# A change to a kernel

A Trainium2 kernel in raw Bass. Each change is traced through the code before it is run; then its result is given, and at the end why.

## The inputs

The reference program's inputs, by name, type and shape:

~~~text
L0_attn_a_x: float32 [8, 512, 128]
L0_attn_a_time_maa_x: float32 [128]
L0_attn_a_time_maa_w: float32 [128]
L0_attn_a_time_maa_k: float32 [128]
L0_attn_a_time_maa_v: float32 [128]
L0_attn_a_time_maa_r: float32 [128]
L0_attn_a_time_maa_g: float32 [128]
L0_attn_a_time_maa_w1: float32 [128, 160]
L0_attn_a_time_maa_w2: float32 [5, 32, 128]
L0_attn_a_time_decay: float32 [128]
L0_attn_a_time_decay_w1: float32 [128, 64]
L0_attn_a_time_decay_w2: float32 [64, 128]
L0_attn_a_time_faaaa: float32 [16, 8]
L0_attn_a_W_r: float32 [128, 128]
L0_attn_a_W_k: float32 [128, 128]
L0_attn_a_W_v: float32 [128, 128]
L0_attn_a_W_g: float32 [128, 128]
L0_attn_a_W_o: float32 [128, 128]
L0_attn_a_ln_gamma: float32 [128]
L0_attn_a_ln_beta: float32 [128]
L0_attn_b_Wq: float32 [128, 128]
L0_attn_b_Wk: float32 [128, 128]
L0_attn_b_Wv: float32 [128, 128]
L0_attn_b_Wo: float32 [128, 128]
L0_attn_b_Wqp: float32 [128, 128]
L0_attn_b_Wkp: float32 [128, 128]
L0_attn_b_lambda_raw: float32 [16]
L0_ffn_router_w: float32 [8, 128]
L0_ffn_w1: float32 [8, 256, 128]
L0_ffn_w2: float32 [8, 128, 256]
~~~

## The kernel

This version passes the check below. Parts that the changes do not touch are left out, as marked.

~~~python
from contextlib import ExitStack
import numpy as np
import concourse.bass as bass
from concourse import mybir
ALU = mybir.AluOpType
ACT = mybir.ActivationFunctionType
F32 = mybir.dt.float32
F32R = mybir.dt.float32r
BF16 = mybir.dt.bfloat16
AX_X = mybir.AxisListType.X
P = 128
NB = 8
T = 512
TC = T // P
NT = NB * TC
C = 128
H = 16
HD = C // H
# ... lines 19 to 28 left out
def constants():
    rows = np.arange(P)
    head_of_channel, head_of_column = rows // HD, rows % H
# ... lines 32 to 35 left out
    sel[:, 64 + P:64 + 2 * P] = (head_of_column[:, None] == head_of_column[None, :]) / HD
    sel[:, 64 + 2 * P:64 + 3 * P] = (head_of_channel[:, None] == head_of_channel[None, :]) / HD
# ... lines 38 to 46 left out
def layout(inputs):
# ... lines 48 to 50 left out
    by_column = np.arange(P).reshape(H, HD).T.reshape(P)
# ... lines 52 to 59 left out
    out = {
# ... lines 61 to 65 left out
        "columns": np.stack([
# ... lines 67 to 70 left out
        "lambda_raw": np.repeat(t["lambda_raw"], HD)[:, None],
# ... lines 72 to 76 left out
class Loaded:
# ... lines 78 to 81 left out
    def load(self, sp, *sources):
        for tile, source in zip(self.tiles, sources):
            sp.dma_start(tile[:, 0:source.shape[1]], source).then_inc(self.landed, 16)
# ... lines 85 to 95 left out
def load(nc, aps, rows, mixing, experts, attention):
    EARLY = 2 * T
    x, ident, codes, sel = rows.x, rows.ident, rows.codes, aps["selections"]
    with nc.Block() as block:
        @block.sync
        def _(sp):
            sp.dma_start(x[:, 0:EARLY], aps["x"][:, 0:EARLY]).then_inc(rows.loaded, 16)
            sp.dma_start(ident[:], aps["ident"]).then_inc(rows.loaded, 16)
            mixing.load(sp, aps["rwkv_weights"], aps["columns"], sel[:, 0:64 + 3 * P], sel[:, 64 + 3 * P:64 + 7 * P])
            sp.dma_start(x[:, EARLY:], aps["x"][:, EARLY:]).then_inc(rows.rest_loaded, 16)
            sp.dma_start(codes[:], aps["codes"]).then_inc(rows.rest_loaded, 16)
            experts.load(sp, aps["router"], aps["w1"], aps["w2"])
            attention.load(sp, aps["attn_weights"], sel[:, 64 + 2 * P:64 + 3 * P], sel[:, 64 + 7 * P:64 + 8 * P],
# ... lines 109 to 121 left out
        self.engine, self.order, self.start, self.each, self.n = engine, order, call * each, each, 0
# ... lines 123 to 128 left out
class Norm:
# ... lines 130 to 144 left out
    def on_vector(self, v, b, wait_free=None):
        self.statistics(v, b)
        self.scale(v, b, wait_free)
    def statistics(self, v, b):
        nc, step = self.nc, Steps(v, self.order, b, 3)
        for t in range(TC):
            last = nc.vector.bn_stats(self.stats[:, t, :], self.x[:, bass.ds(b * T + t * P, P)])
        step(last)
        even, odd = self.stats[:, :, 0:3], self.stats[:, :, 3:6]
        nc.vector.tensor_tensor(self.sums[:], even, odd, ALU.add)
        step(nc.vector.tensor_tensor(self.gap[:], even[:, :, 1], odd[:, :, 1], ALU.subtract))
        nc.vector.tensor_scalar(self.mean[:], self.sums[:, :, 1], 0.5, None, ALU.mult)
        nc.vector.scalar_tensor_tensor(self.gap_square[:], self.gap[:], 0.25, self.gap[:], ALU.mult, ALU.mult)
        step(nc.vector.tensor_scalar(self.inner[:], self.sums[:, :, 2], 1.0 / C, LN_EPS, ALU.mult, ALU.add))
        nc.vector.tensor_tensor(self.var_eps[:], self.inner[:], self.gap_square[:],
                                ALU.add).then_inc(self.variance_ready, 1)
        step.done()
# ... lines 162 to 174 left out
def rwkv_phase(nc, x, ident, minus_half, rest_loaded, started, loads):
    J = HD
# ... lines 177 to 180 left out
    with ExitStack() as ctx:
# ... lines 182 to 185 left out
        def sem(name):
            return ctx.enter_context(nc.semaphore(f"rwkv_{name}"))
# ... lines 188 to 194 left out
        norm = Norm(nc, sb, sem, x, minus_half, started)
# ... lines 196 to 253 left out
        def _(pe):
# ... lines 255 to 257 left out
            def turn(b):
                pe.wait_ge(norm.normed, b + 1)
                for t in range(TC):
                    last = nc.tensor.transpose(ps_t[:, t * P:(t + 1) * P], norm.xn[:, t * P:(t + 1) * P], ident[:])
# ... lines 262 to 452 left out
        def _(pool):
# ... lines 454 to 467 left out
            def chunk(b, s, first=False, late=False, last=False):
                for n in range(J):
# ... lines 470 to 472 left out
                    if n == 5 and not (late or last):
                        norm.on_pool(pool, b + 2)
            norm.on_pool(pool, 0)
            norm.on_pool(pool, 1)
# ... lines 477 to 486 left out
        def _(v):
# ... lines 488 to 491 left out
            norm.on_vector(v, 0)
# ... lines 493 to 552 left out
            def chunk(b, s, first=False, late=False, last=False):
                for n in range(J):
# ... lines 555 to 567 left out
                    if n == 4 and not (late or last):
                        norm.statistics(v, b + 2)
                    if n == 7 and not (late or last):
                        norm.scale(v, b + 2)
            norm.on_vector(v, 1, (turned, 1))
            for slot in range(J):
                front(0, 0, slot, first=True)
            v.wait_ge(rest_loaded, 32)
            chunk(0, 0, first=True)
            with v.Fori(0, NB // 2 - 2) as i:
                chunk(i * 2 + 1, 1)
                chunk(i * 2 + 2, 0)
            chunk(NB - 3, 1)
            chunk(NB - 2, 0, late=True)
            chunk(NB - 1, 1, last=True)
            for slot in range(J):
                tail(NB - 1, 1, slot)
def attention_phase(nc, x, ident, minus_half, started, loads):
    UH = H // 2
    FR = 24
    ROWS = 3 * FR
    PIECES = 12
    SCALE = HD ** -0.5
    WIDTH = [2 * P, 2 * P, 3 * P, 4 * P]
    PLACE = {0: (0, 4 * P), 1: (4 * P, 3 * P), 3: (7 * P, P), 2: (8 * P, 2 * P)}
    PT = 10 * P
    FRONT = ["turn", "q", "k", "qp", "kp", "msq", "msk"]
    NEXT = ["v", "M0a"]
    BEFORE = ["E3", "FT", "FW"]
    MID = ["v", "M0b", "E3", "FT", "M1a", "FW", "E0", "turn", "q", "M1b", "k", "qp", "E1", "kp",
           "M0a", "E2", "msq", "msk"]
    ORDERS = {
        "start": FRONT[:5] + ["v"] + FRONT[5:],
        "start1": FRONT,
        "start2": ["M0a"],
        "first": [n for n in MID if n not in BEFORE],
        "mid": MID,
        "late": [n for n in MID if n not in FRONT],
        "last": [n for n in MID if n not in FRONT + NEXT],
        "end": BEFORE,
    }
    n_of = {kind: len(order) for kind, order in ORDERS.items()}
    n_begin = n_of["start"] + n_of["start1"] + n_of["start2"]
    def turn_of(kind, b, name):
        place = ORDERS[kind].index(name)
        if kind in ("start", "start1", "start2"):
            return place + {"start": 0, "start1": n_of["start"], "start2": n_of["start"] + n_of["start1"]}[kind]
        if kind == "first":
            return n_begin + place
        if kind in ("mid", "late"):
            return (b - 1) * len(MID) + n_begin + n_of["first"] + place
        before_last = n_begin + n_of["first"] + (NB - 3) * len(MID) + n_of["late"]
        return before_last + place + (n_of["last"] if kind == "end" else 0)
    with ExitStack() as ctx:
        def sb(name, shape, dt=F32):
            return ctx.enter_context(nc.sbuf_tensor(f"attn_{name}", shape, dt))
        def ps(name, shape, dt=F32):
            return ctx.enter_context(nc.psum_tensor(f"attn_{name}", list(shape), dt))
        def sem(name):
            return ctx.enter_context(nc.semaphore(f"attn_{name}"))
        scratch = [[nc.dram_tensor(f"attn_scratch{s}{side}", (6, HD, H, T), F32, kind="Internal").ap()
                    for side in range(2)] for s in range(2)]
        w, mean_head, mask_f32, col = loads.tiles
        W_Q, W_K, W_QP, W_KP, W_V, W_O = (n * P for n in range(6))
        mask = sb("mask", [P, P], BF16)
        ident_b = sb("ident_b", [P, P], BF16)
        norm = Norm(nc, sb, sem, x, minus_half, started)
        xT = sb("xT", [P, T])
        value = [sb(f"value{s}", [P, 3, T]) for s in range(2)]
        parts = [sb(f"parts{s}", [P, 6, T], F32R) for s in range(2)]
        amp = [sb(f"amp{s}", [P, T]) for s in range(2)]
        tmp = [sb(f"tmp{s}", [P, T]) for s in range(2)]
        stack = [[sb(f"stack{s}{q}", [ROWS + 2, UH, T], F32R) for q in range(2)] for s in range(2)]
        v_ones = sb("v_ones", [P, 2, TC, H, 32])
        probs = sb("probs", [P, 2, 4, PT])
        maxima = sb("maxima", [P, TC, UH])
        neg_max = [sb(f"neg_max{half}", [4, 2, T], F32R) for half in range(2)]
        o_rows = sb("o_rows", [P, T])
        inv = sb("inv", [P, TC * 4])
        o_norm = sb("o_norm", [P, TC, C])
        oT = sb("oT", [P, T])
        ps_h = [ps(f"ps_h{s}", [P, 2 * T]) for s in range(2)]
        ps_g = [ps(f"ps_g{s}", [P, T]) for s in range(2)]
# ... lines 651 to 656 stand in the diff
        dve_feature = sem("dve_feature")
        pool_feature = sem("pool_feature")
        kept = sem("kept")
        stacked = [[sem(f"stacked{q}{half}") for half in range(2)] for q in range(2)]
        neg_max_high = sem("neg_max_high")
        neg_max_landed = [sem("neg_max_landed0"), sem("neg_max_landed1")]
        g_done = sem("g_done")
        g_free = sem("g_free")
        h_done = sem("h_done")
        exp_done = sem("exp_done")
        masked = sem("masked")
        av_done = sem("av_done")
        o_ready = sem("o_ready")
        inv_ready = sem("inv_ready")
        pool_passed, sp_passed = sem("pool_passed"), sem("sp_passed")
        NA, NV, NP = 14, 10, 8
        KEPT = 12 * 16
        STACK = 6 * 16
        block = ctx.enter_context(nc.Block())
        def keep_parts(sp, s):
            for side in range(2):
                for part in range(6):
                    sp.dma_start(scratch[s][side][part].rearrange("d h t -> h d t"),
                                 parts[side][:, part, :].bitcast(F32)).then_inc(kept, 16)
        def stack_heads(sp, s, q, half):
            for side in range(2):
                for a, low in enumerate(((0, 0, 1), (0, 1, 0))[side]):
                    sp.dma_start(stack[side][q][FR * a:FR * (a + 1), 4 * half:4 * half + 4, :].bitcast(F32),
                                 scratch[s][side].rearrange("x d h t -> (x d) h t")[
                                     FR * low:FR * (low + 1), q * UH + 4 * half:q * UH + 4 * half + 4, :]).then_inc(
                                         stacked[q][half], 16)
        @block.sync
        def _(sp):
            sp.wait_ge(dve_feature, NV)
# ... lines 691 to 696 stand in the diff
            def body(b, s):
                wait_apart(sp, dve_feature, (b + 2) * NV, sp_passed)
                wait_apart(sp, pool_feature, (b + 2) * NP, sp_passed)
                for q in range(2):
                    for half in range(2):
                        wait_apart(sp, stacked[q][half], (b + 1) * STACK, sp_passed)
                keep_parts(sp, 1 - s)
                wait_apart(sp, kept, (b + 2) * KEPT, sp_passed)
                for q in range(2):
                    for half in range(2):
                        wait_apart(sp, h_done, (b * 2 + q) * PIECES + 6 * half + 6, sp_passed)
                        stack_heads(sp, 1 - s, q, half)
            body(0, 0)
            with sp.Fori(0, NB // 2 - 1) as i:
                body(i * 2 + 1, 1)
                body(i * 2 + 2, 0)
        @block.tensor
        def _(pe):
            mm = nc.tensor.matmul
            loads.wait(pe)
            pe.wait_ge(prepared, 1)
            def use(kind, b, name):
                n = turn_of(kind, b, name)
                if not isinstance(n, int) or n > 0:
                    pe.wait_ge(f_free, n)
            def front(kind, b, name):
                use(kind, b - 1 if name == "v" else b - 2, name)
                if name == "turn":
                    pe.wait_ge(norm.normed, b + 1)
                    for t in range(TC):
                        last = nc.tensor.transpose(ps_f[:, t * P:(t + 1) * P], norm.xn[:, t * P:(t + 1) * P], ident[:])
                elif name == "v":
                    for t in range(TC):
                        last = mm(ps_f[:, t * P:(t + 1) * P], xT[:, t * P:(t + 1) * P], w[:, W_V:W_V + P],
                                  start=True, stop=True)
                elif name in ("msq", "msk"):
                    s = name == "msk"
                    pe.wait_ge(pool_feature, b * NP + 1 + s)
                    last = mm(ps_f[:], mean_head[:], tmp[s][:], start=True, stop=True)
                else:
                    at = {"q": W_Q, "k": W_K, "qp": W_QP, "kp": W_KP}[name]
                    last = mm(ps_f[:], w[:, at:at + P], xT[:], start=True, stop=True)
                last.then_inc(f_done, 1)
            def scores_for_maximum(b, q, h, tiles, first):
                u = b * 2 + q
                if h % 4 == 0 and tiles[0] == 0:
                    pe.wait_ge(stacked[q][h // 4], (b + 1) * STACK)
                for t in tiles:
                    n = h * TC + t
                    if not (first and n < 2):
                        pe.wait_ge(g_free, u * UH * TC + n - 1)
                    out, width = ps_g[n % 2], WIDTH[t]
                    mm(out[:, 0:width], stack[0][q][0:ROWS, h, t * P:(t + 1) * P], stack[1][q][0:ROWS, h, 0:width],
                       start=True, stop=False)
                    mm(out[:, t * P:(t + 1) * P], ident_b[:], mask[:], start=False, stop=True).then_inc(g_done, 1)
            def turn_maxima(kind, b, name, u):
                half = name.endswith("b")
                pe.wait_ge(g_free, u * UH * TC + (half + 1) * 4 * TC)
                use(kind, b, name)
                for t in range(TC):
                    last = mm(ps_f[0:4, t * P:(t + 1) * P], maxima[:, t, 4 * half:4 * half + 4], ident[:],
                              start=True, stop=True)
                last.then_inc(f_done, 1)
            def scores(b, q, p, piece, first):
                u = b * 2 + q
                if p % 2 == 0 and piece == 0:
                    pe.wait_ge(neg_max_landed[p // 2], (u + 1) * 32)
                def tile(out, h, j):
                    return mm(out, stack[1][q][0:ROWS + 2, h, j * P:(j + 1) * P],
                              stack[0][q][0:ROWS + 2, h, j * P:T], start=True, stop=True)
                n = 3 * p + piece
                if not (first and n < 2):
                    pe.wait_ge(exp_done, u * PIECES + n - 1)
                out = ps_h[n % 2]
                if piece < 2:
                    h = 2 * p + piece
                    for j in (0, 1, 3):
                        at, width = PLACE[j]
                        last = tile(out[:, at:at + width], h, j)
                else:
# ... lines 777 to 780 left out
            def weigh_values(b, s, g, first, tiles):
# ... lines 782 to 785 left out
                for j in tiles:
                    at, width = PLACE[j]
                    for hh in range(4):
                        last = mm(ps_o[32 * hh:32 * hh + 32, j * P:T], v_ones[:, s, j, 4 * g + hh, :],
# ... lines 790 to 883 left out
        def _(act):
# ... lines 885 to 887 left out
            def front(kind, b, s, name):
# ... lines 889 to 894 left out
                elif name == "v":
                    fn(v_ones[:, s, :, :, 0:HD].rearrange("p t h d -> p (t h) d"),
                       ps_f[:].rearrange("p (n d) -> p n d", d=HD), ACT.Copy).then_inc(f_free, 1)
# ... lines 898 to 907 left out
                elif name == "phase":
# ... lines 909 to 911 left out
                elif name == "softplus":
# ... lines 913 to 947 left out
            def send_maxima(kind, b, name, u, q):
# ... lines 949 to 954 left out
                for part in range(2):
                    act.dma_start(stack[0][q][ROWS + part:ROWS + part + 1, 4 * half:4 * half + 4, :].bitcast(F32),
# ... lines 957 to 960 left out
            def between(kind, b, s, here):
# ... lines 962 to 969 left out
                    send_maxima(kind, b, "M0b", b * 2, 0)
                if here == (0, 2, 0) and not first:
                    turned_copy(kind, b)
                if here == (0, 2, 1):
                    send_maxima(kind, b, "M1a", b * 2 + 1, 1)
                if here == (0, 3, 0):
                    take_output(b, 0, None if first else e("E3"))
                if here == (1, 0, 1):
                    send_maxima(kind, b, "M1b", b * 2 + 1, 1)
                if here == (1, 1, 0):
                    take_output(b, 1, e("E0"))
                if here == (1, 2, 1) and not last:
                    send_maxima(kind, b, "M0a", b * 2 + 2, 0)
                if here == (1, 3, 0):
                    take_output(b, 2, e("E1"))
                if ahead:
                    for name in {(0, 3, 2): ("turn",), (1, 0, 0): ("q",), (1, 0, 2): ("k",), (1, 1, 0): ("qp",),
                                 (1, 1, 1): ("decay",), (1, 1, 2): ("kp",), (1, 2, 0): ("phase",),
                                 (1, 2, 1): ("softplus",), (1, 3, 0): ("circle",), (1, 3, 1): ("msq",),
                                 (1, 3, 2): ("msk", "rms", "inverse")}.get(here, ()):
                        front(kind, b + 2, s, name)
            def body(kind, b, s):
                for q in range(2):
                    for p in range(4):
                        for piece in range(3):
                            exponentials(b, q, p, piece, kind == "first")
                            between(kind, b, s, (q, p, piece))
            act.wait_ge(prepared, 1)
            for name in ("turn", "q", "k", "qp", "kp", "v", "decay", "phase", "softplus", "circle", "msq", "msk", "rms",
                         "inverse"):
                front("start", 0, 0, name)
            for name in ("turn", "q", "k", "qp", "kp", "decay", "phase", "softplus", "circle", "msq", "msk", "rms",
                         "inverse"):
                front("start1", 1, 1, name)
            send_maxima("start2", 0, "M0a", 0, 0)
            body("first", 0, 0)
            with act.Fori(0, NB // 2 - 2) as i:
                body("mid", i * 2 + 1, 1)
                body("mid", i * 2 + 2, 0)
            body("mid", NB - 3, 1)
            body("late", NB - 2, 0)
            body("last", NB - 1, 1)
            take_output(NB - 1, 3, turn_of("last", NB - 1, "E2"))
            turned_copy("end", 0)
        @block.gpsimd
        def _(pool):
            tt = nc.gpsimd.tensor_tensor
            def zero_above(b, g, q, p):
                wait_apart(pool, exp_done, (b * 2 + q) * PIECES + 3 * p + 3, pool_passed)
                for j in range(TC):
                    at = PLACE[j][0]
                    tile = probs[:, g % 2, :, at:at + P]
                    last = nc.gpsimd.affine_select(out=tile, in_=tile, compare_op=ALU.is_ge, fill=0.0, base=0,
                                                   pattern=[[0, 4], [1, P]], channel_multiplier=-1)
                last.then_inc(masked, 1)
            def squares(b):
                for s in range(2):
                    pool.wait_ge(dve_feature, b * NV + 5 + s)
                    tt(tmp[s][:], amp[s][:], amp[s][:], ALU.mult).then_inc(pool_feature, 1)
            def products(b):
                for s in range(2):
                    pool.wait_ge(act_feature, b * NA + 8 + 2 * s)
                    pool.wait_ge(dve_feature, b * NV + 7 + s)
                    for n in (1, 2):
                        tt(value[s][:, n, :], value[s][:, n, :], amp[s][:], ALU.mult).then_inc(pool_feature, 1)
            def lows(b):
                for s in range(2):
                    pool.wait_ge(dve_feature, b * NV + 9 + s)
                    tt(parts[s][:, 3:6, :], value[s][:], parts[s][:, 0:3, :].bitcast(F32), ALU.subtract).then_inc(pool_feature, 1)
            def body(kind, b):
                ahead = kind not in ("late", "last")
                for q in range(2):
                    for p in range(4):
                        if q == 0 and p == 0 and kind != "last":
                            products(b + 1)
                            lows(b + 1)
                        if p % 2:
                            zero_above(b, 2 * q + p // 2, q, p)
                        if q == 0 and p == 2 and ahead:
                            norm.on_pool(pool, b + 2)
# ... lines 1050 to 1055 stand in the diff
            norm.on_pool(pool, 1)
            squares(1)
            body("first", 0)
            with pool.Fori(0, NB - 3) as i:
                body("mid", i + 1)
            body("late", NB - 2)
            body("last", NB - 1)
# ... lines 1063 to 1074 stand in the diff
            ts(col[:, 0:1], col[:, 1:2], LAMBDA_MAX, None, ALU.mult)
            nc.vector.tensor_copy(mask[:], mask_f32[:])
            nc.vector.tensor_copy(ident_b[:], ident[:]).then_inc(prepared, 1)
            v.wait_ge(prepared, 1)
            def front(kind, b, step, first=False):
                got = lambda other: turn_of(kind, b - 2, other) + 1
                if step == "norm":
                    norm.on_vector(v, b)
                if step == "size":
                    for s, name in enumerate(("q", "k")):
                        v.wait_ge(f_free, got(name))
                        stt(tmp[s][:], value[s][:, 0, :], -1.0, value[s][:, 0, :], ALU.mult, ALU.max).then_inc(dve_feature, 1)
                if step == "phase":
                    for s in range(2):
                        v.wait_ge(act_feature, b * NA + 3 + s)
                        stt(value[s][:, 1, :], value[s][:, 2, :], -1.0, value[s][:, 2, :], ALU.mult, ALU.max).then_inc(dve_feature, 1)
                if step == "softplus":
                    for s in range(2):
                        v.wait_ge(act_feature, b * NA + 5 + s)
                        stt(amp[s][:], value[s][:, 0, :], 0.0, tmp[s][:], ALU.max, ALU.add).then_inc(dve_feature, 1)
                if step == "amplitude":
                    for s in range(2):
                        v.wait_ge(act_feature, b * NA + 13 + s)
                        if s == 0:
                            stt(amp[s][:], amp[s][:], col[:, 0:1], tmp[s][:], ALU.mult, ALU.mult).then_inc(dve_feature, 1)
                        else:
                            tt(amp[s][:], amp[s][:], tmp[s][:], ALU.mult).then_inc(dve_feature, 1)
                if step == "high":
                    for s in range(2):
                        v.wait_ge(pool_feature, b * NP + 4 + 2 * s)
                        if not first and s == 0:
                            v.wait_ge(kept, b * KEPT)
                        nc.vector.tensor_copy(parts[s][:, 0:3, :], value[s][:]).then_inc(dve_feature, 1)
            def take_maxima(b, q, h, t):
                u = b * 2 + q
                n = h * TC + t
                v.wait_ge(g_done, u * UH * TC + n + 1)
                nc.vector.tensor_reduce(maxima[:, t, h:h + 1], ps_g[n % 2][:, 0:(t + 1) * P], AX_X,
                                        ALU.max).then_inc(g_free, 1)
            def low_maxima(name, u):
                half = int(name.endswith("b"))
                v.wait_ge(neg_max_high, u * 2 + half + 1)
                stt(neg_max[half][:, 1, :], ps_f[0:4, :], -1.0, neg_max[half][:, 0, :].bitcast(F32), ALU.mult,
                    ALU.subtract).then_inc(f_free, 1)
            def normalise(kind, b, name, g, count):
                v.wait_ge(f_done, turn_of(kind, b, name) + 1)
                rows = ps_f[:].rearrange("p (n c) -> p n c", c=32)
                nc.vector.reciprocal(inv[:], rows[:, :, HD]).then_inc(inv_ready, 1)
                v.wait_ge(inv_ready, count + 1)
                tt(o_norm[:, :, 4 * g * HD:4 * (g + 1) * HD].rearrange("p t (h d) -> p t h d", d=HD),
                   rows[:, :, 0:HD].rearrange("p (t h) d -> p t h d", t=TC),
                   inv[:].rearrange("p (t h) -> p t h", t=TC).unsqueeze(3).broadcast_to([P, TC, 4, HD]),
                   ALU.mult).then_inc(f_free, 1)
            def add_output(kind, b, of):
                v.wait_ge(f_done, turn_of(kind, b, "FW") + 1)
                rows = x[:, bass.ds(of * T, T)]
                tt(rows, rows, ps_f[:], ALU.add).then_inc(f_free, 1)
            def between(kind, b, here):
                first, last = kind == "first", kind == "last"
                ahead = kind not in ("late", "last")
                if here == (0, 0, 2) and not last:
                    front(kind, b + 1, "amplitude")
                if here == (0, 1, 0):
                    low_maxima("M0b", b * 2)
                if here == (0, 1, 1) and not last:
                    front(kind, b + 1, "high")
                if here == (0, 1, 1) and not first:
                    normalise(kind, b, "E3", 3, b * 4 - 1)
                if here == (0, 1, 2) and ahead:
                    norm.statistics(v, b + 2)
                if here == (0, 2, 1):
                    low_maxima("M1a", b * 2 + 1)
                if here == (0, 2, 2) and not first:
                    add_output(kind, b, b - 1)
                if here == (0, 3, 0) and ahead:
                    norm.scale(v, b + 2)
                if here == (0, 3, 1):
                    normalise(kind, b, "E0", 0, b * 4)
                if here == (1, 0, 1):
                    low_maxima("M1b", b * 2 + 1)
                if here == (1, 1, 0) and ahead:
                    front(kind, b + 2, "size")
                if here == (1, 1, 1):
                    normalise(kind, b, "E1", 1, b * 4 + 1)
                if here == (1, 2, 1) and not last:
                    low_maxima("M0a", b * 2 + 2)
                if here == (1, 2, 1) and ahead:
                    front(kind, b + 2, "phase")
                if here == (1, 3, 0) and ahead:
                    front(kind, b + 2, "softplus")
                if here == (1, 3, 1):
                    normalise(kind, b, "E2", 2, b * 4 + 2)
            def body(kind, b):
                for q in range(2):
                    for p in range(4):
                        for piece in range(3):
                            if not (kind == "last" and q == 1):
                                at = 8 * p + (0, 3, 6)[piece]
# ... lines 1173 to 1179 stand in the diff
            for h in range(UH):
                for t in range(TC):
                    take_maxima(0, 0, h, t)
                if h == 4:
                    low_maxima("M0a", 0)
            body("first", 0)
            with v.Fori(0, NB - 3) as i:
                body("mid", i + 1)
            body("late", NB - 2)
            body("last", NB - 1)
            normalise("end", 0, "E3", 3, NB * 4 - 1)
            add_output("end", 0, NB - 1)
def moe_phase(nc, phase, rows, loads, sources=None):
    x, ident, minus_half, codes, started = rows.x, rows.ident, rows.minus_half, rows.codes, rows.started
    with ExitStack() as ctx:
        def sb(name, shape, dt=F32):
            return ctx.enter_context(nc.sbuf_tensor(f"{phase}_{name}", shape, dt))
        def ps(name, shape=(P, 512), dt=F32):
            return ctx.enter_context(nc.psum_tensor(f"{phase}_{name}", list(shape), dt))
        def sem(name):
            return ctx.enter_context(nc.semaphore(f"{phase}_{name}"))
        router, w1_cols, w2_cols = loads.tiles
        w1_high = sb("w1_high", [P, NE * HC * P], F32R)
        w1_low = sb("w1_low", [P, NE * HC * P], F32R)
        norm = Norm(nc, sb, sem, x, minus_half, started)
        xT = sb("xT", [P, 2, T])
        x_high = sb("x_high", [P, 2, T], F32R)
        x_low = sb("x_low", [P, 2, T], F32R)
        logits = sb("logits", [P, TC, NE])
        code = sb("code", [P, TC, NE])
        first = sb("first", [P, TC, NE])
        second = sb("second", [P, TC, NE])
        rest = sb("rest", [P, TC, NE])
        top = sb("top", [P, 4, TC])
        share = sb("share", [P, 4, TC])
        gate = sb("gate", [P, 2, TC, NE])
        hidden = sb("hidden", [P, 2, HC, T])
        ps_t = ps("ps_t")
        ps_logits = ps("ps_logits")
        ps_h = [[ps(f"ps_h{s}{k}") for k in range(HC)] for s in range(2)]
        ps_y = [ps(f"ps_y{s}") for s in range(2)]
        weights_split = sem("weights_split")
        weight_high = sem("weight_high")
        gate_order = sem("gate_order")
        gate_ready = sem("gate_ready")
        transposed = sem("transposed")
        high_ready = sem("high_ready")
        low_ready = sem("low_ready")
        logits_done = sem("logits_done")
        gap_ready = sem("gap_ready")
        exp_ready = sem("exp_ready")
        hidden_done = sem("hidden_done")
        gelu_done = sem("gelu_done")
        y_done = sem("y_done")
        y_used = sem("y_used")
        block = ctx.enter_context(nc.Block())
        @block.sync
        def _(sp):
            if sources is not None:
                loads.load(sp, *sources)
        @block.gpsimd
        def _(pool):
            with pool.Fori(0, NB) as b:
                norm.on_pool(pool, b)
        @block.tensor
        def _(pe):
            loads.wait(pe)
            def turn(b):
                pe.wait_ge(norm.normed, b + 1)
                for t in range(TC):
                    last = nc.tensor.transpose(ps_t[:, t * P:(t + 1) * P], norm.xn[:, t * P:(t + 1) * P], ident[:])
                last.then_inc(transposed, 1)
            def route(b, s):
                pe.wait_ge(high_ready, b + 1)
                for t in range(TC):
                    last = nc.tensor.matmul(ps_logits[:, t * NE:(t + 1) * NE], xT[:, s, t * P:(t + 1) * P],
                                            router[:], start=True, stop=True)
                last.then_inc(logits_done, 1)
            def up(b, s, e, wait_slot=True):
                if e == 0:
# ... lines 1260 to 1331 left out
        def _(v):
# ... lines 1333 to 1336 left out
            def gates(b, s):
                step = Steps(v, gate_order, b, 16)
# ... lines 1339 to 1341 left out
                step(nc.vector.tensor_copy(logits[:], ps_logits[:, 0:TC * NE]))
                step(tr(top[:, 0, :], logits[:], AX_X, ALU.max))
                for pick, value, at, left in ((first, 0, 1, logits), (second, 2, 3, rest)):
                    step(tt(pick[:], left[:], wide(top[:, value, :]), ALU.is_equal))
                    step(tt(code[:], pick[:], codes[:].rearrange("p (t e) -> p t e", t=TC), ALU.mult))
                    step(tr(top[:, at, :], code[:], AX_X, ALU.max))
                    step(tt(pick[:], code[:], wide(top[:, at, :]), ALU.is_equal))
                    if pick is first:
                        step(nc.vector.scalar_tensor_tensor(rest[:], first[:], LOWEST, logits[:], ALU.mult, ALU.add))
                        step(tr(top[:, 2, :], rest[:], AX_X, ALU.max))
                tt(share[:, 3, :], top[:, 2, :], top[:, 0, :], ALU.subtract).then_inc(gap_ready, 1)
                v.wait_ge(exp_ready, b + 1)
                step(ts(share[:, 1, :], share[:, 0, :], 1.0, None, ALU.add))
                step(nc.vector.reciprocal(share[:, 1, :], share[:, 1, :]))
                step(tt(share[:, 2, :], share[:, 0, :], share[:, 1, :], ALU.mult))
                tt(first[:], first[:], wide(share[:, 1, :]), ALU.mult)
                step(tt(second[:], second[:], wide(share[:, 2, :]), ALU.mult))
                tt(gate[:, s], first[:], second[:], ALU.add).then_inc(gate_ready, 1)
                step.done()
# ... lines 1361 to 1370 left out
            def chunk(b, s, last=False):
                for e in range(NE):
                    add(b, s, e)
                    if not last:
                        if e == 2:
                            norm.on_vector(v, b + 1, (transposed, b + 1))
# ... lines 1377 to 1380 left out
            norm.on_vector(v, 0)
# ... lines 1382 to 1392 left out
def program(nc, aps, out):
    with ExitStack() as ctx:
# ... lines 1395 to 1408 left out
        with nc.Block() as block:
            @block.sync
            def _(sp):
                sp.dma_start(out, rows.x[:]).then_inc(stored, 16)
                sp.wait_ge(stored, 16)
# ... lines 1414 to 1424 left out
~~~

## The check

Each version is built for the chip and then run in the instruction-level simulator with its race detector on. The run must end, and the outputs must be finite and agree with the reference within bounds. A version can fail by a data race, a semaphore race, a deadlock, NaN or inf, wrong values, a read of memory that it has not written, or a refusal by the build. The simulator fills memory that was never written with NaN and refuses most reads of bytes that still belong to an earlier tile. The race detector takes semaphore waits and drains, with what follows from them, as order. Queue order serves between TensorE's matmuls and transposes, except in the row-tile case below; on another engine it does not order a compute instruction's write after an earlier compute instruction's read, whatever the distance. It also counts as data races, when nothing orders them, two engines on one PSUM bank and 32-partition quadrant, reads included; two matmuls from different row tiles of one tiling mode into one bank and quadrant; and two Pool instructions in which different Q7 cores both read or both write the same 16 partitions, the cores being counted from each operand's start partition. A wait on an engine's compute instruction covers its earlier compute instructions. Most reads of SBUF or PSUM bytes last written under another tensor's name are refused, padding included.

## Change 1, to the kernel above

~~~diff
--- before.py
+++ after.py
@@ -651,6 +651,7 @@
         ps_o = ps("ps_o", [P, T])
         ps_f = ps("ps_f", [P, T])
         prepared, lambda_ready = sem("prepared"), sem("lambda_ready")
+        filled = sem("filled")
         f_done = sem("f_done")
         f_free = sem("f_free")
         act_feature = sem("act_feature")
@@ -691,6 +692,7 @@
             sp.wait_ge(pool_feature, NP)
             keep_parts(sp, 0)
             sp.wait_ge(kept, KEPT)
+            sp.wait_ge(filled, 4)
             for q in range(2):
                 for half in range(2):
                     stack_heads(sp, 0, q, half)
@@ -1050,6 +1052,12 @@
                         if q == 1 and p == 2 and ahead:
                             squares(b + 2)
             norm.on_pool(pool, 0)
+            for s in range(2):
+                nc.gpsimd.memset(v_ones[:, s, :, :, HD:HD + 1], 1.0)
+                nc.gpsimd.memset(v_ones[:, s, :, :, HD + 1:32], 0.0).then_inc(filled, 1)
+                pool.wait_ge(filled, 2 * s + 1)
+                nc.gpsimd.memset(stack[1][s][64:ROWS + 2].bitcast(F32), 1.0).then_inc(filled, 1)
+                pool.wait_ge(filled, 2 * s + 2)
             squares(0)
             products(0)
             lows(0)
@@ -1063,12 +1071,9 @@
         @block.vector
         def _(v):
             tt, ts, stt = nc.vector.tensor_tensor, nc.vector.tensor_scalar, nc.vector.scalar_tensor_tensor
+            norm.on_vector(v, 0)
             loads.wait(v)
             v.wait_ge(lambda_ready, 1)
-            for s in range(2):
-                nc.vector.memset(v_ones[:, s, :, :, HD:HD + 1], 1.0)
-                nc.vector.memset(v_ones[:, s, :, :, HD + 1:32], 0.0)
-                nc.vector.memset(stack[1][s][64:ROWS + 2].bitcast(F32), 1.0)
             nc.vector.memset(col[:, 2:3], 1.0)
             nc.vector.memset(col[:, 3:4], AMP_EPS)
             nc.vector.memset(col[:, 4:5], PI / 2)
@@ -1173,7 +1178,7 @@
                                 for n in range(at, at + (3, 3, 2)[piece]):
                                     take_maxima(b + q, 1 - q, n // TC, n % TC)
                             between(kind, b, (q, p, piece))
-            for step in ("norm", "size", "phase", "softplus", "amplitude", "high"):
+            for step in ("size", "phase", "softplus", "amplitude", "high"):
                 front("start", 0, step, first=True)
             for step in ("norm", "size", "phase", "softplus"):
                 front("start1", 1, step)
~~~

### Trace

1. The diff, hunk by hunk.
 - Hunk 1: a new semaphore `filled`.
 - Hunk 2: SP gains `sp.wait_ge(filled, 4)` between the `kept` wait and the first `stack_heads`.
 - Hunk 3: Pool gains six memsets after `norm.on_pool(pool, 0)`. They write `v_ones` columns 8 and 9 to 31 for s = 0, 1, and partitions 64 to 73 of `stack[1][0]` and `stack[1][1]`. Four of them increment `filled`, and each increment is waited for.
 - Hunk 4: Vector loses those six memsets and runs `norm.on_vector(v, 0)` before `loads.wait(v)`.
 - Hunk 5: `"norm"` leaves the Vector "start" list for block 0; "start1" keeps it for block 1.

2. Values of `filled`. For s = 0 the second memset brings it to 1, `pool.wait_ge(filled, 1)` follows, the stack memset brings it to 2, then comes the wait for 2. For s = 1 the second memset gives 3 (wait 2·1+1 = 3) and the stack memset gives 4 (wait 2·1+2 = 4). Four increments in all match SP's 4. Only Pool increments, and each increment is waited for before the next incrementing instruction. No wait can be met by a different set of increments, and no printed line clears the semaphore. The code before the first `Fori` runs once, so the constants hold.

3. Legality of the Pool memsets. With H = 16, HD = 8 and TC = 4, `v_ones[:, s, :, :, HD:HD + 1]` is [128, 4, 16, 1] and the other slice [128, 4, 16, 23], both fp32 in SBUF. `stack[1][s][64:ROWS + 2]` is partitions 64 to 73 (ROWS = 72), [10, 8, 512], as F32. The Trainium skill lists memset among GPSIMD operations and forbids it PSUM only; none of these is PSUM. Dim 0 alone moves across partitions, and the bytes and values equal those of the removed Vector lines. No new tensor is allocated, so the space total is unchanged.

4. Can different Q7 cores write the same 16 partitions? The check counts cores from each operand's start partition. For `v_ones`, starting at 0, partitions 64 to 79 belong to core 4. For the stack slice, starting at 64, partitions 64 to 73 belong to core 0. So a `v_ones` memset beside a stack memset is a hazard without a wait, and the Trainium skill says that consecutive Pool instructions are no barrier between cores.
 - `v_ones` s = 0, then stack s = 0: the wait for 1 stands between, and covers the unsignalled column-8 memset and the earlier norm work too.
 - Stack s = 0, then `v_ones` s = 1: the wait for 2.
 - `v_ones` s = 1, then stack s = 1: the wait for 3.
 - Stack s = 1, then `squares(0)`, which writes `tmp` from partition 0: the wait for 4.
 - The two `v_ones` memsets of one s both start at 0, so the core map agrees, and columns 8 and 9 to 31 are disjoint.
 Every change of start partition has its wait.

5. Does the stack memset race with the SP DMAs? `stack_heads` writes rows FR·a to FR·(a+1), a = 0, 1, 2, so rows 0 to 71. Rows 64 to 71 overlap the memset and must receive the DMA after it. SP issues the first `stack_heads` after `sp.wait_ge(filled, 4)`. It had also waited `sp.wait_ge(pool_feature, NP)`, with NP = 8: `squares(0)` gives 2, `products(0)` 4, `lows(0)` 2, all later on Pool than the memsets. The order is therefore doubly held. Later `body` trips of SP write the same rows with nothing from Pool in between, so rows 72 and 73 keep 1.0 to the last trip.

6. Does PE read rows 72 and 73 after they are written? `tile` in `scores` reads `stack[1][q][0:ROWS + 2, ...]`. For q = 0, `scores` waits `neg_max_landed`, which depends on maxima of `scores_for_maximum`, which waits `stacked[q][h // 4]` at (b+1)·STACK. Those increments come from DMAs issued after `filled` reached 4. SP waits for 4 before any half of either q, so q = 1 is covered as well. The names are the same ones that PE reads.

7. Does PE read the `v_ones` padding after the memsets? `weigh_values` reads all 32 columns of `v_ones[:, s, j, 4 * g + hh, :]`. Its weights come from exponentials of `scores`, hence after `stacked`, hence after `filled` = 4. The waits inside `weigh_values` are partly left out, but PE's own wait on `stacked` must come earlier for any probability to exist. Both s = 0 (block 0) and s = 1 (block 1) were filled before that. Columns 0 to 7 still come from ACT's `front` for "v".

8. Was ACT relying on the old order? ACT waits `prepared`, which Vector formerly raised after its memsets. Now ACT's first "v" write to `v_ones[:, 0, :, :, 0:HD]` is not ordered with Pool's memsets. Is any byte shared? Each 32-element row spans 128 bytes: ACT writes bytes 0 to 31, Pool 32 to 35 and 36 to 127. The row step is 128 bytes for all three, so the sets interleave and never meet. For these two writes, ACT's and Pool's in SBUF, a race needs the same memory, so exact byte sets give none. Only a detector working on outer ranges could complain, and the check's wording does not say that it does.

9. Vector's reorder: can it deadlock? `norm.on_vector(v, 0)` runs `statistics`, raises `variance_ready`, then `scale`. Lines 162 to 174 and 130 to 144 are left out, but Pool's partner `norm.on_pool(pool, 0)` precedes Pool's fills and all of its feature waits. Pool therefore does not depend on `prepared` or `lambda_ready` to serve it. After the norm, Vector waits for its loads and `lambda_ready`. The latter's producer is left out; ACT's shown wait for `prepared` precedes its features. Nothing printed makes a lambda producer wait for the absence of a norm. PE waits for `prepared` and then `normed`, both now coming in the other order, which is harmless.

10. Does the moved norm read something too early? It reads `x` columns 0 to 511 and the norm's own tiles. `x` was brought up to date in an earlier phase. The waits it now precedes concern weights and a lambda column, and neither is an operand of `statistics`: `bn_stats` reads `self.x`, the rest reads `stats`, `sums`, `gap`, `mean` and `inner`. How one block is ordered after another is not printed, but a wait for a weight load or for the lambda column is not what would order Vector after its own last `x` writes.

11. Counts of the norm. Block 0 ran once in the old list and runs once now; block 1 remains in "start1", and `body` calls `norm.statistics(v, b + 2)` from block 2 on. `Steps(v, self.order, b, 3)` therefore keeps its sequence 0, 1, 2. The overwrite of `xn` by block 1 still comes after `front("start", 0, "size")`, whose `f_free` wait for "q" lies beyond "turn" of block 0.

12. What did Vector lose with the removed lines? No Vector instruction read `v_ones` or `stack`. The following `col` memsets and `ts(col[:, 0:1], ...)` keep both waits in front of them, and `prepared` is still raised by the `ident_b` copy.

13. Weighing. No fault was met. The riskiest new accesses are the stack memsets from partition 64 amid Pool work from partition 0; `pool.wait_ge(filled, 2 * s + 1)` and `pool.wait_ge(filled, 2 * s + 2)` close both sides. Against the DMAs, `sp.wait_ge(filled, 4)` closes the overlap. What remains is the unordered but byte-disjoint ACT write in step 8 and the unprinted norm lines. The forecast is that the version passes.

Verdict before the run: it passes the check (chance of passing: 88 in 100).

### Result

The version passed the check.

## Why change 1 passed

A near version failed with a data race:

~~~text
RaceCondition: Serialization hazard (Pool instruction with Q7 core 4 writing SBUF partitions 64-79 then Pool instruction with Q7 core 0 writing SBUF partitions 64-79): the earlier instruction is Pool instruction #128 and engine Pool is only synchronized with Pool instructions through #125 when the current instruction issues; two Q7 cores both reading, or both writing, the same 16 SBUF partitions at the same time can corrupt data and hang the Pool engine (seen on trn2 hardware). Make the Pool engine wait for the earlier instruction's completion before it issues the current one.
Earlier instruction:
[cut]
~~~

From that version to this one:

~~~diff
--- before.py
+++ after.py
@@ -693,5 +693,5 @@
             keep_parts(sp, 0)
             sp.wait_ge(kept, KEPT)
-            sp.wait_ge(filled, 2)
+            sp.wait_ge(filled, 4)
             for q in range(2):
                 for half in range(2):
@@ -1055,6 +1055,8 @@
             for s in range(2):
                 nc.gpsimd.memset(v_ones[:, s, :, :, HD:HD + 1], 1.0)
-                nc.gpsimd.memset(v_ones[:, s, :, :, HD + 1:32], 0.0)
+                nc.gpsimd.memset(v_ones[:, s, :, :, HD + 1:32], 0.0).then_inc(filled, 1)
+                pool.wait_ge(filled, 2 * s + 1)
                 nc.gpsimd.memset(stack[1][s][64:ROWS + 2].bitcast(F32), 1.0).then_inc(filled, 1)
+                pool.wait_ge(filled, 2 * s + 2)
             squares(0)
             products(0)
~~~

The riskiest place is the run of new Pool memsets. The `v_ones` memsets start at partition 0, so partitions 64 to 79 fall to Q7 core 4. The `stack[1][s][64:ROWS + 2]` memset starts at partition 64, so its partitions 64 to 73 fall to core 0. The rule is in the check and in the message: two cores must not write the same 16 partitions unless the Pool engine waits. The Trainium skill adds that consecutive Pool instructions are no barrier between cores.

`pool.wait_ge(filled, 2 * s + 1)` stands between each `v_ones` pair and its stack memset, and `pool.wait_ge(filled, 2 * s + 2)` stands before the next work from partition 0. The values run 1, 2, 3, 4, so SP's `sp.wait_ge(filled, 4)` means that all six memsets have landed before the first `stack_heads` writes rows 64 to 71.

The near version had neither Pool wait, and only the stack memsets raised `filled`. Its message names core 4 writing partitions 64-79 and then core 0 writing them, with Pool synchronized only through #125 against #128. The pair is likely the zero memset of `v_ones` followed by the stack memset; the cut message does not name it. Dropping only the second wait is not run. The pass is a simulator result.

On a chip. No chip run of this version is shown, and a pass in the simulator leaves that open.

The trace in hindsight. The forecast was right. Step 4 decided it: it listed each change of start partition and the wait that stands there, and the near version's message names the same pair of cores. One detail of step 10 is false: in the printed `statistics`, `mean` is written and not read, and `gap_square`, which the list omits, is read. Nothing rests on it, since both are the norm's own tiles.

Step 8's doubt, ACT's unordered write to bytes 0 to 31 of each 128-byte `v_ones` row against Pool's 32 to 127, is settled for this detector by the pass. Step 9 rested on left-out norm lines and on the unseen producer of `lambda_ready`; the pass shows no deadlock in the simulator. Step 10 rested on the unprinted ordering between phases, and the run raised no race there.

To carry over. When memsets move to Pool, compare the start partitions of neighbouring Pool operands, and check that a completion wait stands wherever different Q7 cores would write the same 16 partitions.
